# A change to a kernel

A Trainium2 kernel in raw Bass. Each change is traced through the code before it is run; then its result is given, and at the end why.

## The inputs

The reference program's inputs, by name, type and shape:

~~~text
L0_attn_u: float32 [8, 512, 256]
L0_attn_W_in: float32 [256, 1156]
L0_attn_conv_w: float32 [640, 4]
L0_attn_conv_b: float32 [640]
L0_attn_dt_bias: float32 [4]
L0_attn_A_log: float32 [4]
L0_attn_D: float32 [4]
L0_attn_norm_w: float32 [512]
L0_attn_W_out: float32 [512, 256]
L0_ffn_router_w: float32 [16, 256]
L0_ffn_w_gate: float32 [16, 256, 176]
L0_ffn_w_up: float32 [16, 256, 176]
L0_ffn_w_down: float32 [16, 176, 256]
L0_ffn_sh_gate: float32 [256, 704]
L0_ffn_sh_up: float32 [256, 704]
L0_ffn_sh_down: float32 [704, 256]
L0_ffn_sh_gate_w: float32 [256, 1]
~~~

## The kernel

This version passes the check below. Parts that the changes do not touch are left out, as marked.

~~~python
import numpy as np
import concourse.bass as bass
from concourse import mybir
from contextlib import ExitStack
BATCH, SEQ, D_MODEL = 8, 512, 256
TOKENS = BATCH * SEQ
HEADS, HEAD_DIM, STATE = 4, 128, 64
D_INNER = HEADS * HEAD_DIM
TAPS = 4
EXPERTS, TOP_K, I_MOE, I_SHARED = 16, 4, 176, 704
LN_EPS = 1e-5
P = 128
KD = D_MODEL // P
CHUNK = 128
QS = SEQ // CHUNK
# ... lines 16 to 26 left out
W_COLS = KD * P * 2 + D_MODEL
G_OFF, U_OFF, D_OFF = 0, KD * P, 2 * KD * P
def sandwich_kernel(nc, u, w_in, w_out, small_d,
# ... lines 30 to 34 left out
    def sem(name):
        if name not in sems:
            sems[name] = whole.enter_context(nc.semaphore(name))
        return sems[name]
# ... lines 39 to 42 left out
    with whole:
# ... lines 44 to 46 left out
        xt_hi = alloc(whole, "xt_hi", [P, KD, TOKENS], F32R)
        xt_lo = alloc(whole, "xt_lo", [P, KD, TOKENS], F32R)
        ident = alloc(whole, "ident", [P, P])
        exponent = alloc(whole, "exponent", [P, QS])
        rw_hi = alloc(whole, "rw_hi", [P, KD, GATES], F32R)
        rw_lo = alloc(whole, "rw_lo", [P, KD, GATES], F32R)
        with ExitStack() as st:
            win_hi = alloc(st, "win_hi", [P, KD, W_IN_COLS], F32R)
            win_lo = alloc(st, "win_lo", [P, KD, W_IN_COLS], F32R)
            wo_hi = alloc(st, "wo_hi", [P, HEADS, D_MODEL], F32R)
            wo_lo = alloc(st, "wo_lo", [P, HEADS, D_MODEL], F32R)
            rw_raw = alloc(st, "rw_raw", [P, KD, GATES])
# ... lines 59 to 80 left out
            dt = [alloc(st, f"dt{i}", [P, QS * HEADS]) for i in range(2)]
            a_dt = [alloc(st, f"a_dt{i}", [P, QS * HEADS]) for i in range(2)]
            carry = [alloc(st, f"carry{i}", [P, QS * 2]) for i in range(2)]
            x_in = alloc(st, "x_in", [P, QS, D_MODEL])
            x_norm = alloc(st, "x_norm", [P, QS, D_MODEL])
            st0 = alloc(st, "st0", [P, QS, 6])
            mv0 = alloc(st, "mv0", [P, QS, 2])
            ve0 = alloc(st, "ve0", [P, QS])
            rs0 = alloc(st, "rs0", [P, QS])
            am = [alloc(st, f"am{i}", [P, HEADS, P]) for i in range(2)]
            am_all = [alloc(st, f"am_all{i}", [P, 2, 2, STATE]) for i in range(2)]
            decay = [alloc(st, f"decay{i}", [P, HEADS, P]) for i in range(2)]
            mix = [alloc(st, f"mix{i}", [P, HEADS, P]) for i in range(2)]
            xs = [alloc(st, f"xs{i}", [P, HEADS, P]) for i in range(2)]
            xw = alloc(st, "xw", [P, HEADS, P])
            cb = [alloc(st, f"cb{i}", [P, P]) for i in range(2)]
            ce = [alloc(st, f"ce{i}", [P, 2, P]) for i in range(2)]
            b_tok = [alloc(st, f"b_tok{i}", [P, STATE]) for i in range(2)]
            state = alloc(st, "state", [P, 2, P])
            state_dec = alloc(st, "state_dec", [P, 2, P])
            xd = [alloc(st, f"xd{i}", [P, HEADS, P]) for i in range(2)]
            y_sum = alloc(st, "y_sum", [P, HEADS, P])
            yg = alloc(st, "yg", [P, HEADS, P])
            yg_hi = [alloc(st, f"yg_hi{i}", [P, HEADS, P], F32R) for i in range(2)]
            yg_lo = [alloc(st, f"yg_lo{i}", [P, HEADS, P], F32R) for i in range(2)]
            ysq = alloc(st, "ysq", [P, HEADS, P])
            sq_pair = alloc(st, "sq_pair", [P, 2, P])
            sq_sum = [alloc(st, f"sq_sum{i}", [P, P]) for i in range(2)]
            x_res = [alloc(st, f"x_res{i}", [P, D_MODEL]) for i in range(2)]
            shifted = alloc(st, "shifted", [P, D_MODEL])
            x1 = [alloc(st, f"x1_{i}", [P, D_MODEL]) for i in range(2)]
            xn2 = alloc(st, "xn2", [P, D_MODEL])
            st1 = alloc(st, "st1", [P, 6]); mv1 = alloc(st, "mv1", [P, 2])
            sse = alloc(st, "sse", [P, 1]); ve1 = alloc(st, "ve1", [P, 1]); rs1 = alloc(st, "rs1", [P, 1])
            st2 = alloc(st, "st2", [P, 6]); mv2 = alloc(st, "mv2", [P, 2])
            ve2 = alloc(st, "ve2", [P, 1]); rs2 = alloc(st, "rs2", [P, 1])
            win_raw = xbc[1][:].rearrange("p a b -> p (a b)")[:, 0:KD * W_IN_COLS].rearrange(
                "p (k n) -> p k n", k=KD)
            wo_raw = gate_z[1][:].rearrange("p a b -> p (a b)")[:, 0:HEADS * D_MODEL].rearrange(
                "p (k n) -> p k n", k=HEADS)
            wo_scaled = gate_z[1][:].rearrange("p a b -> p (a b)")[:, HEADS * D_MODEL:2 * HEADS * D_MODEL].rearrange(
                "p (k n) -> p k n", k=HEADS)
            def bank(name, dt=F32):
                return st.enter_context(nc.psum_tensor(name, [P, 512], dt))
            pa = [bank("pa0"), bank("pa1")]
            p_seg, p_cum, p_y, p_state, p_xt, p_misc = (
                bank(n) for n in ("p_seg", "p_cum", "p_y", "p_state", "p_xt", "p_misc"))
# ... lines 128 to 191 stand in the diff
                TILE_ORDER += [("x", m), ("z", m)]
            NT = len(TILE_ORDER)
            def tiles(i):
                return list(enumerate(TILE_ORDER))[2 * i:2 * i + 2]
            with nc.Block() as block:
                @block.sync
                def _(sp):
                    sp.dma_start(win_raw, w_in.rearrange("(k p) n -> p k n", p=P)).then_inc(sem("win_loaded"), 16)
                    def x_load(b):
                        sp.wait_ge(sem("x_normed"), b)
                        sp.dma_start(x_in[:], u_tiles(b)).then_inc(sem("x_loaded"), 16)
                    u4 = u.rearrange("b (q p) d -> b p q d", p=P)
                    def u_tiles(b):
                        return u4[b] if isinstance(b, int) else u4[bass.ds(b, 1)].rearrange("a p q d -> (a p) q d")
                    consts = [(ident[:], ident_d), (causal[:], causal_d), (later[:], later_d),
                             (small[:], small_d),
                             (rw_raw[:], gates_w.rearrange("(k p) e -> p k e", p=P))]
                    x_load(0)
                    for dst, src in consts:
                        sp.dma_start(dst, src).then_inc(sem("consts_loaded"), 16)
                    sp.dma_start(wo_raw, w_out.rearrange("(h p) n -> p h n", p=P)).then_inc(sem("wo_loaded"), 16)
                    x_tiles = u.rearrange("b (q p) d -> (b q) p d", p=P)
                    def tile_of(ap, j):
                        return ap[j] if isinstance(j, int) else ap[bass.ds(j, 1)].rearrange("a p d -> (a p) d")
                    def v(b, par, q):
                        j = b * QS + q
                        sp.wait_ge(sem(f"x1_done{q % 2}"), b * 2 + q // 2)
                        sp.dma_start(x_res[q % 2][:], tile_of(x_tiles, j)).then_inc(sem(f"res_loaded{q % 2}"), 16)
                    def r(b, par, q):
# ... lines 221 to 231 stand in the diff
                def _(pool):
                    nc.gpsimd.memset(exponent[:], -0.5)
                    nc.gpsimd.memset(ones[:], 1.0).then_inc(sem("pool_consts"), 1)
                    pool.wait_ge(sem("pool_consts"), 1)
                    def la(b):
                        pool.wait_ge(sem("ve0_done"), b + 1)
                        nc.gpsimd.tensor_tensor(rs0[:], ve0[:], exponent[:], ALU.pow).then_inc(sem("rs0_done"), 1)
                    def d(b, par, q):
                        j, c = b * QS + q, q % 2
                        if q < QS - 1:
                            pool.wait_ge(sem("xs_done"), j + 1)
                            pool.wait_ge(sem("decay_done"), j + 1)
                            pool.wait_ge(sem("state_filled"), b * 3 + q)
                            nc.gpsimd.tensor_tensor(xw[:], xs[c][:], decay[c][:, :, P - 1:P].to_broadcast([P, HEADS, P]), ALU.mult).then_inc(sem("xw_done"), 1)
                        if q:
                            pool.wait_ge(sem("ce_done"), j + 1)
                            nc.gpsimd.tensor_tensor(ce[c][:], ce[c][:], c_act[par][:, q * P:(q + 1) * P].unsqueeze(1).to_broadcast([P, 2, P]), ALU.mult).then_inc(sem("ce_c_done"), 1)
                    def a(b, par, q):
                        c = q % 2
                        pool.wait_ge(sem("silu_done"), (b + 1) * XBC_TILES)
                        pool.wait_ge(sem("y_sum_done"), before(b, q))
                        nc.gpsimd.tensor_tensor(xd[c][:], xbc[par][:, 0:HEADS, q * P:(q + 1) * P], d_row.unsqueeze(2).to_broadcast([P, HEADS, P]), ALU.mult).then_inc(sem("xd_done"), 1)
                    def bb(b, par, q):
                        j, c = b * QS + q, q % 2
                        if 0 < q < QS - 1:
                            pool.wait_ge(sem("state_done"), b * 3 + q)
                            pool.wait_ge(sem("carry_done"), b + 1)
                            nc.gpsimd.tensor_tensor(state_dec[:], state[:], carry[par][:, q * 2:(q + 1) * 2].unsqueeze(2).to_broadcast([P, 2, P]), ALU.mult).then_inc(sem("state_dec_done"), 1)
                    def g(b, par, q):
                        j, c = b * QS + q, q % 2
                        pool.wait_ge(sem("yg_hi_done"), j + 1)
                        pool.wait_ge(sem("yg_done"), j + 1)
                        pool.wait_ge(sem("v_filled"), before(b, q))
                        nc.gpsimd.tensor_tensor(yg_lo[c][:], yg[:], f32(yg_hi[c][:]), ALU.subtract).then_inc(sem("yg_lo_done"), 1)
                        pool.wait_ge(sem("ysq_done"), j + 1)
                        pool.wait_ge(sem("sq_sum_done"), j)
                        nc.gpsimd.tensor_tensor(sq_pair[:], ysq[:, 0:2, :], ysq[:, 2:4, :], ALU.add).then_inc(sem("sq_pair_done"), 1)
                        pool.wait_ge(sem("sq_pair_done"), j + 1)
                        nc.gpsimd.tensor_tensor(sq_sum[c][:], sq_pair[:, 0, :], sq_pair[:, 1, :], ALU.add).then_inc(sem("sq_sum_done"), 1)
                    def v(b, par, q):
                        pool.wait_ge(sem("ve1_done"), b * QS + q + 1)
                        nc.gpsimd.tensor_tensor(rs1[:], ve1[:], exponent[:, 0:1], ALU.pow).then_inc(sem("rs1_done"), 1)
                    def r(b, par, q):
                        pool.wait_ge(sem("ve2_done"), b * QS + q + 1)
                        pool.wait_ge(sem("xn2_done"), b * QS + q)
                        nc.gpsimd.tensor_tensor(rs2[:], ve2[:], exponent[:, 0:1], ALU.pow).then_inc(sem("rs2_done"), 1)
                    walk({**nothing, "la": la, "a": a, "d": d, "b": bb, "g": g, "v": v, "r": r}, pool.Fori)
                @block.scalar
                def _(act):
# ... lines 281 to 291 left out
                    def lc(b):
                        for k in range(KD):
                            act.wait_ge(sem("xt_filled"), b * 2 + k + 1)
                            nc.scalar.activation(xt_hi[:, k, bass.ds(b * SEQ, SEQ)], pa[k][:], ACT.Copy).then_inc(sem("xt_hi_done"), 1)
# ... lines 296 to 305 left out
                    def s(b, par, i):
                        if i == 0:
                            if not isinstance(b, int) or b > 1:
# ... lines 309 to 313 left out
                        for n, (kind, m) in tiles(i):
                            act.wait_ge(sem("proj_filled"), b * NT + n + 1)
                            src = pa[n % 2]
                            free = sem(f"pa{n % 2}_free")
                            if kind == "dt":
                                if not (isinstance(b, int) and b == 0):
                                    act.wait_ge(sem("dtt_filled"), b)
                                nc.scalar.activation(dt_rows[:], src[0:HEADS, :], ACT.Copy).then_inc(free, 1)
                            elif kind == "z":
                                nc.scalar.activation(gate_z[par][:, m, :], src[:], ACT.Silu).then_inc(free, 1)
                            else:
                                o = CONV_ORDER.index(m)
                                act.wait_ge(sem("conv_done"), b * XBC_TILES + max(o - 1, 0))
                                if isinstance(b, int) and b == 0 and o == 0:
# ... lines 328 to 335 left out
                    def p(b, par):
                        if isinstance(b, int) and b == 0 or "p" in EXP_FIRST:
# ... lines 338 to 342 left out
                        if isinstance(b, int) and b == 0:
# ... lines 344 to 382 left out
                            steps_ahead(b + 1, 1 - par, 0)
                    def g(b, par, q):
                        j, c = b * QS + q, q % 2
                        act.wait_ge(sem("yg_done"), j + 1)
                        act.wait_ge(sem("v_filled"), before(b, q))
                        act.wait_ge(sem("yg_lo_done"), before(b, q))
                        nc.scalar.activation(yg_hi[c][:], yg[:], ACT.Copy).then_inc(sem("yg_hi_done"), 1)
                        act.wait_ge(sem("sq_pair_done"), j)
                        nc.scalar.activation(ysq[:], yg[:], ACT.Square).then_inc(sem("ysq_done"), 1)
                    def t(b, par, q):
                        j = b * QS + q
                        act.wait_ge(sem("t2_filled"), j + 1)
                        nc.scalar.activation(xt_hi[:, :, bass.ds(j * P, P)], pa[1][:, 0:KD * P].rearrange("p (k n) -> p k n", k=KD), ACT.Copy).then_inc(sem("t2_hi_done"), 1)
                    walk({**nothing, "lc": lc, "s": s, "p": p, "a": a, "d": d, "m": m, "g": g, "t": t}, act.Fori)
                @block.vector
                def _(dve):
                    for i in range(2):
                        last = nc.vector.memset(conv_in[i][:, 0:TAPS - 1], 0.0)
                    last.then_inc(sem("pads_zero"), 1)
                    def setup():
                        dve.wait_ge(sem("win_hi_done"), 1)
                        nc.vector.tensor_tensor(win_lo[:], win_raw, f32(win_hi[:]), ALU.subtract).then_inc(sem("win_lo_done"), 1)
                        dve.wait_ge(sem("rw_hi_done"), 1)
                        nc.vector.tensor_tensor(rw_lo[:], rw_raw[:], f32(rw_hi[:]), ALU.subtract).then_inc(sem("rw_lo_done"), 1)
                        dve.wait_ge(sem("a_exp"), 1)
                        nc.vector.tensor_scalar(aneg_row[:], aneg_row[:], -1.0, None, ALU.mult).then_inc(sem("a_neg"), 1)
                        dve.wait_ge(sem("wo_hi_done"), 1)
                        nc.vector.tensor_tensor(wo_lo[:], wo_scaled, f32(wo_hi[:]), ALU.subtract).then_inc(sem("wo_lo_done"), 1)
                    def la(b):
                        dve.wait_ge(sem("x_loaded"), b * 16 + 16)
                        for q in range(QS):
                            last = nc.vector.bn_stats(st0[:, q, :], x_in[:, q, :])
                        last.then_inc(sem("st0_done"), 1)
                        dve.wait_ge(sem("st0_done"), b + 1)
                        hold(dve)
                        for q in range(QS):
                            last = nc.vector.bn_aggr(mv0[:, q, :], st0[:, q, :])
                        last.then_inc(sem("mv0_done"), 1)
                        dve.wait_ge(sem("mv0_done"), b + 1)
                        nc.vector.tensor_scalar(ve0[:].unsqueeze(2), mv0[:, :, 1:2], LN_EPS, None, ALU.add).then_inc(sem("ve0_done"), 1)
                    def lb(b):
                        dve.wait_ge(sem("rs0_done"), b + 1)
                        dve.wait_ge(sem("xt_filled"), b * 2)
                        for q in range(QS):
                            last = nc.vector.tensor_scalar(x_norm[:, q, :], x_in[:, q, :], mv0[:, q, 0:1], rs0[:, q:q + 1], ALU.subtract, ALU.mult)
                        last.then_inc(sem("x_normed"), 1)
                    def lc(b):
                        for k in range(KD):
# ... lines 431 to 437 stand in the diff
                        nc.vector.tensor_tensor(dt_y[:].rearrange("p (q h) -> p q h", h=HEADS), p_misc[:, DTT].rearrange("p (q h) -> p q h", h=HEADS), dtb_row.unsqueeze(1).to_broadcast([P, QS, HEADS]), ALU.add).then_inc(sem("dt_y_done"), 1)
                        dve.wait_ge(sem("dt_y_done"), b + 1)
                        nc.vector.tensor_scalar(dt_neg[:], dt_y[:], -1.0, None, ALU.mult).then_inc(sem("dt_neg_done"), 1)
                        dve.wait_ge(sem("dt_neg_done"), b + 1)
                        nc.vector.tensor_tensor(dt_nabs[:], dt_y[:], dt_neg[:], ALU.min).then_inc(sem("dt_nabs_done"), 1)
                    def s(b, par, i):
                        for slot, (kind, m) in tiles(i):
                            if kind != "x":
                                continue
                            o = CONV_ORDER.index(m)
                            dve.wait_ge(sem("conv_in_done"), b * XBC_TILES + o + 1)
                            dve.wait_ge(sem(f"pa{slot % 2}_free"), use_s(b, slot))
                            for k in range(TAPS - 1):
                                last = nc.vector.scalar_tensor_tensor(conv_acc[o % 2][:], conv_in[o % 2][:, k:k + SEQ], conv_taps[:, m, k:k + 1], conv_acc[o % 2][:], ALU.mult, ALU.add)
                                if k < TAPS - 2:
                                    last.then_inc(sem("tap_done"), 1)
                                    dve.wait_ge(sem("tap_done"), (b * XBC_TILES + o) * (TAPS - 2) + k + 1)
                            last.then_inc(sem("conv_done"), 1)
                            if o == 0:
                                step_sizes(b)
                    def p(b, par):
                        dve.wait_ge(sem("dt_l_done"), b + 1)
                        nc.vector.scalar_tensor_tensor(dt[par][:], dt_y[:], 0.0, dt_l[:], ALU.max, ALU.add).then_inc(sem("dt_done"), 1)
                        dve.wait_ge(sem("dt_done"), b + 1)
                        nc.vector.tensor_tensor(a_dt[par][:].rearrange("p (q h) -> p q h", h=HEADS), dt[par][:].rearrange("p (q h) -> p q h", h=HEADS), aneg_row[:].unsqueeze(1).to_broadcast([P, QS, HEADS]), ALU.mult).then_inc(sem("a_dt_done"), 1)
                    def a(b, par, q):
                        j, c = b * QS + q, q % 2
                        dve.wait_ge(sem("misc_filled"), j + 1)
                        dve.wait_ge(sem("mix_done"), before(b, q))
                        nc.vector.tensor_tensor(cb[c][:], p_misc[:, CB], causal[:], ALU.mult).then_inc(sem("cb_done"), 1)
                    def d(b, par, q):
                        j, c = b * QS + q, q % 2
                        dve.wait_ge(sem("cb_done"), j + 1)
                        dve.wait_ge(sem("decay_done"), j + 1)
                        dve.wait_ge(sem("y_filled"), before(b, q))
                        nc.vector.tensor_tensor(mix[c][:], decay[c][:], cb[c][:].unsqueeze(1).to_broadcast([P, HEADS, P]), ALU.mult).then_inc(sem("mix_done"), 1)
                    def bb(b, par, q):
                        j, c = b * QS + q, q % 2
                        if q < QS - 1:
                            dve.wait_ge(sem("state_filled"), b * 3 + q + 1)
                            if q:
                                dve.wait_ge(sem("state_dec_done"), b * 2 + q)
                                nc.vector.tensor_tensor(state[:], state_dec[:], p_state[:, 0:2 * P].rearrange("p (h l) -> p h l", h=2), ALU.add).then_inc(sem("state_done"), 1)
                            else:
                                nc.vector.tensor_copy(state[:], p_state[:, 0:2 * P].rearrange("p (h l) -> p h l", h=2)).then_inc(sem("state_done"), 1)
                    def g(b, par, q):
                        j, c = b * QS + q, q % 2
# ... lines 485 to 492 left out
                    def v(b, par, q):
                        j = b * QS + q
                        dve.wait_ge(sem("v_filled"), j + 1)
                        nc.vector.bn_stats(st1[:], pa[0][:, 0:D_MODEL]).then_inc(sem("st1_done"), 1)
                        nc.vector.tensor_scalar(sse[:], pa[0][:, D_MODEL:D_MODEL + 1], 1.0 / D_INNER, LN_EPS, ALU.mult, ALU.add).then_inc(sem("sse_done"), 1)
# ... lines 498 to 503 left out
                    def r(b, par, q):
                        j, c = b * QS + q, q % 2
                        dve.wait_ge(sem("rs1_done"), j + 1)
                        nc.vector.tensor_scalar(shifted[:], pa[0][:, 0:D_MODEL], mv1[:, 0:1], rs1[:], ALU.subtract, ALU.mult).then_inc(sem("pa0_free"), 1)
                        dve.wait_ge(sem("pa0_free"), use_v(b, q))
                        dve.wait_ge(sem(f"res_loaded{c}"), (b * 2 + q // 2) * 16 + 16)
                        dve.wait_ge(sem(f"x1_stored{c}"), (b * 2 + q // 2) * 16)
                        dve.wait_ge(sem("xn2_done"), j)
                        nc.vector.tensor_tensor(x1[c][:], x_res[c][:], shifted[:], ALU.add).then_inc(sem(f"x1_done{c}"), 1)
                        dve.wait_ge(sem(f"x1_done{c}"), b * 2 + q // 2 + 1)
                        nc.vector.bn_stats(st2[:], x1[c][:]).then_inc(sem("st2_done"), 1)
                        dve.wait_ge(sem("st2_done"), j + 1)
                        hold(dve)
                        nc.vector.bn_aggr(mv2[:], st2[:]).then_inc(sem("mv2_done"), 1)
                        dve.wait_ge(sem("mv2_done"), j + 1)
                        nc.vector.tensor_scalar(ve2[:], mv2[:, 1:2], LN_EPS, None, ALU.add).then_inc(sem("ve2_done"), 1)
                    def n(b, par, q):
                        j, c = b * QS + q, q % 2
                        dve.wait_ge(sem("rs2_done"), j + 1)
                        dve.wait_ge(sem("t2_filled"), j)
                        nc.vector.tensor_scalar(xn2[:], x1[c][:], mv2[:, 0:1], rs2[:], ALU.subtract, ALU.mult).then_inc(sem("xn2_done"), 1)
                    def t(b, par, q):
                        j = b * QS + q
                        dve.wait_ge(sem("t2_hi_done"), j + 1)
                        part = bass.ds(j * P, P)
                        nc.vector.tensor_tensor(xt_lo[:, :, part], pa[1][:, 0:KD * P].rearrange("p (k n) -> p k n", k=KD), f32(xt_hi[:, :, part]), ALU.subtract).then_inc(sem("pa1_free"), 1)
                    walk({**nothing, "la": la, "lb": lb, "lc": lc, "s": s, "p": p, "a": a, "d": d, "b": bb, "g": g, "v": v, "r": r, "n": n, "t": t}, dve.Fori)
                @block.tensor
                def _(pe):
                    pe.wait_ge(sem("consts_loaded"), 16 * 5)
                    pe.wait_ge(sem("pool_consts"), 1)
                    def three(out, lh, ll, rh, rl, start, stop):
                        nc.tensor.matmul(out, lh, rh, start=start, stop=False)
                        nc.tensor.matmul(out, lh, rl, start=False, stop=False)
                        return nc.tensor.matmul(out, ll, rh, start=False, stop=stop)
                    def lc(b):
                        pe.wait_ge(sem("x_normed"), b + 1)
                        for k in range(KD):
                            pe.wait_ge(sem(f"pa{k}_free"), use_l(b, k) - 1)
                            for q in range(QS):
                                last = nc.tensor.transpose(pa[k][:, q * P:(q + 1) * P], x_norm[:, q, k * P:(k + 1) * P], ident[:])
                            last.then_inc(sem("xt_filled"), 1)
                    def turn_steps(b):
                        pe.wait_ge(sem("pa0_free"), use_s(b, 0))
                        if not (isinstance(b, int) and b == 0):
                            pe.wait_ge(sem("cb_done"), (b - 1) * QS + TURNED_AT)
                            pe.wait_ge(sem("b_tok_done"), (b - 1) * QS + TURNED_AT)
                        hold(pe)
                        for q in range(QS):
                            last = nc.tensor.transpose(p_misc[:, 192 + q * HEADS:192 + (q + 1) * HEADS], dt_rows[:, q * P:(q + 1) * P], ident[0:HEADS, 0:HEADS])
                        last.then_inc(sem("dtt_filled"), 1)
                    def s(b, par, i):
                        if isinstance(b, int) and b == 0:
                            pe.wait_ge(sem("win_lo_done"), 1)
                        for n, (kind, m) in tiles(i):
                            pe.wait_ge(sem(f"pa{n % 2}_free"), use_s(b, n) - 1)
                            if kind == "dt":
                                c0, w = DT_COL, HEADS
                            elif kind == "z":
                                c0, w = m * P, P
                            else:
                                c0, w = D_INNER + m * P, P
                            for k in range(KD):
                                part = bass.ds(b * SEQ, SEQ)
                                last = three(pa[n % 2][0:w, :], win_hi[:, k, c0:c0 + w], win_lo[:, k, c0:c0 + w],
                                             xt_hi[:, k, part], xt_lo[:, k, part], k == 0, k == KD - 1)
                            last.then_inc(sem("proj_filled"), 1)
                            if n == 1:
                                turn_steps(b)
                    def a(b, par, q):
                        j, c = b * QS + q, q % 2
                        ts = slice(q * P, (q + 1) * P)
                        if q == TURNED_AT and not late(b, BATCH - 1):
                            pe.wait_ge(sem("dt_y_done"), b + 2)
                        if q == 0:
                            pe.wait_ge(sem("dt_y_done"), b + 1)
                            pe.wait_ge(sem("silu_done"), (b + 1) * XBC_TILES)
                            pe.wait_ge(sem("a_dt_done"), b + 1)
                        pe.wait_ge(sem("cb_done"), j)
                        pe.wait_ge(sem("b_tok_done"), j)
                        if q == 0:
                            pe.wait_ge(sem("state_done"), b * 3)
                            totals = a_dt[par][:].rearrange("p (q h g) -> p h q g", h=2, g=2)
                            for half in range(2):
                                last = nc.tensor.matmul(p_state[half * STATE:(half + 1) * STATE, 0:QS * 2], ones[:, 0:STATE], totals[:, half], start=True, stop=True)
                            last.then_inc(sem("tot_filled"), 1)
                        nc.tensor.matmul(p_misc[:, CB], xbc[par][0:STATE, HEADS, ts], c_act[par][0:STATE, ts], start=True, stop=True)
                        nc.tensor.transpose(p_misc[:, BT], xbc[par][0:STATE, HEADS, ts], ident[0:STATE, 0:STATE]).then_inc(sem("misc_filled"), 1)
                        pe.wait_ge(sem("xs_done"), j)
                        for h in range(HEADS):
                            last = nc.tensor.transpose(p_xt[:, h * P:(h + 1) * P], xbc[par][:, h, ts], ident[:])
                        last.then_inc(sem("xt_tok_filled"), 1)
                    def d(b, par, q):
                        j, c = b * QS + q, q % 2
                        pe.wait_ge(sem("am_done"), j + 1)
                        pe.wait_ge(sem("decay_done"), j)
                        pe.wait_ge(sem("ce_done"), j)
                        for h in range(HEADS):
                            nc.tensor.matmul(p_seg[:, h * P:(h + 1) * P], am[c][:, h, :], causal[:], start=True, stop=True)
                        for g in range(2):
                            last = nc.tensor.matmul(p_cum[:, g * P:(g + 1) * P], am_all[c][:, g].rearrange("p h n -> p (h n)"), causal[:], start=True, stop=True)
                        last.then_inc(sem("seg_filled"), 1)
                    def bb(b, par, q):
                        j, c = b * QS + q, q % 2
                        pe.wait_ge(sem("xs_done"), j + 1)
# ... lines 609 to 639 left out
                    def v(b, par, q):
                        j, c = b * QS + q, q % 2
                        if isinstance(b, int) and b == 0 and q == 0:
# ... lines 643 to 646 left out
                        nc.tensor.matmul(pa[0][:, D_MODEL:D_MODEL + 1], sq_sum[c][:], ones[:, 0:1], start=True, stop=True)
                        for h in range(HEADS):
                            last = three(pa[0][:, 0:D_MODEL], yg_hi[c][:, h, :], yg_lo[c][:, h, :], wo_hi[:, h, :], wo_lo[:, h, :], h == 0, h == HEADS - 1)
                        last.then_inc(sem("v_filled"), 1)
                    def t(b, par, q):
# ... lines 652 to 654 left out
                        for k in range(KD):
                            last = nc.tensor.transpose(pa[1][:, k * P:(k + 1) * P], xn2[:, k * P:(k + 1) * P], ident[:])
                        last.then_inc(sem("t2_filled"), 1)
                    walk({**nothing, "lc": lc, "s": s, "a": a, "d": d, "b": bb, "v": v, "t": t}, pe.Fori)
        with ExitStack() as st:
# ... lines 660 to 663 left out
            with ExitStack() as rt:
                logit_rows = [alloc(rt, f"logit_rows{i}", [GATES, SEQ]) for i in range(2)]
                logits = alloc(rt, "logits", [P, TILES, GATES])
                index = alloc(rt, "index", [P, EXPERTS])
# ... lines 668 to 690 left out
                with nc.Block() as block:
                    @block.sync
                    def _(sp):
                        for dst, src in ((index[:], index_d), (spread[:], spread_d.bitcast(BF16))):
                            sp.dma_start(dst, src).then_inc(sem("router_consts"), 16)
                    @block.scalar
                    def _(act):
                        with act.Fori(0, BATCH // 2) as p:
# ... lines 699 to 709 left out
                    def _(dve):
# ... lines 711 to 718 left out
                        with dve.Fori(0, BATCH // 2) as p:
# ... lines 720 to 722 left out
                        for i in range(2):
                            dve.wait_ge(sem(f"logits_done{i}"), BATCH // 2)
# ... lines 725 to 738 left out
                        for k in range(TOP_K):
                            last = nc.vector.tensor_tensor(hit[k][:], index[:].unsqueeze(1).to_broadcast([P, TILES, EXPERTS]), wide(idxf[:, :, k], EXPERTS), ALU.is_equal)
# ... lines 741 to 760 left out
                    def _(pe):
                        def logit_cols(p, i):
                            part = bass.ds((p * 2 + i) * SEQ, SEQ)
                            for k in range(KD):
                                nc.tensor.matmul(p_logit[i][0:GATES, :], rw_hi[:, k, :], xt_hi[:, k, part], start=(k == 0), stop=False)
                                nc.tensor.matmul(p_logit[i][0:GATES, :], rw_hi[:, k, :], xt_lo[:, k, part], start=False, stop=False)
                                last = nc.tensor.matmul(p_logit[i][0:GATES, :], rw_lo[:, k, :], xt_hi[:, k, part], start=False, stop=(k == KD - 1))
                            last.then_inc(sem(f"logit_filled{i}"), 1)
                        with pe.Fori(0, BATCH // 2) as p:
# ... lines 770 to 787 left out
            with ExitStack() as mo:
# ... lines 789 to 803 left out
                def walk_experts(stages, loop):
                    prep, up, down = stages["prep"], stages["up"], stages["down"]
# ... lines 806 to 811 left out
                    def pair(pp, final):
                        for half in range(2):
                            g = pp * 2 + half
                            more = not (final and half)
                            if more:
                                prep(g + 1, 1 - half, pp + half)
                            with loop(0, BATCH - 1) as t:
                                step(g, half, t, (g, half, t + 1))
                            step(g, half, BATCH - 1, (g + 1, 1 - half, 0) if more else None)
                    prep(0, 0, 0)
                    up(0, 0, 0, 0)
                    with loop(0, GROUPS // 2 - 1) as pp:
                        pair(pp, False)
                    pair(GROUPS // 2 - 1, True)
                idle = {"prep": lambda *a: None, "up": lambda *a: None, "down": lambda *a: None}
                with nc.Block() as block:
                    @block.sync
                    def _(sp):
                        with sp.Fori(0, GROUPS) as g:
                            for c in range(GROUP):
                                sp.wait_ge(sem(f"w_ready{c}"), g)
                                sp.dma_start(raw[c][:], moe_w[bass.ds(g * GROUP + c, 1)].rearrange("a p n -> (a p) n")).then_inc(sem(f"raw_loaded{c}"), 16)
                    @block.scalar
                    def _(act):
                        def prep(g, half, uses):
                            act.wait_ge(sem(f"group_done{half}"), uses)
# ... lines 838 to 840 left out
                        def up(g, half, t, c):
                            i = g * BATCH + t
# ... lines 843 to 845 left out
                        def down(g, half, t, c):
                            if c == 0:
                                return
                            i = g * BATCH + t
# ... lines 850 to 854 left out
                        walk_experts({"prep": prep, "up": up, "down": down}, act.Fori)
                    @block.gpsimd
                    def _(pool):
                        def prep(g, half, uses):
# ... lines 859 to 861 left out
                        def down(g, half, t, c):
                            if c == 0:
                                return
                            i = g * BATCH + t
                            pool.wait_ge(sem("partial_done"), i + 1)
                            part = acc[:, bass.ds(t * QS, QS), :]
                            nc.gpsimd.tensor_tensor(part, part, partial[:], ALU.add).then_inc(sem("acc_done"), 1)
                        walk_experts({**idle, "prep": prep, "down": down}, pool.Fori)
                    @block.vector
                    def _(dve):
                        def up(g, half, t, c):
                            i = g * BATCH + t
# ... lines 874 to 884 left out
                        walk_experts({**idle, "up": up}, dve.Fori)
                    @block.tensor
                    def _(pe):
                        def up(g, half, t, c):
                            i = g * BATCH + t
                            part = bass.ds(t * SEQ, SEQ)
                            chunk_g = g * GROUP + c
                            pe.wait_ge(sem(f"w_ready{c}"), g + 1)
                            def project(bank, off):
                                for k in range(KD):
                                    cols = slice(off + k * P, off + (k + 1) * P)
                                    hi, lo = w_hi[half][c][:, cols], w_lo[half][c][:, cols]
                                    nc.tensor.matmul(bank[:], hi, xt_hi[:, k, part], start=(k == 0), stop=False)
                                    nc.tensor.matmul(bank[:], hi, xt_lo[:, k, part], start=False, stop=False)
                                    last = nc.tensor.matmul(bank[:], lo, xt_hi[:, k, part], start=False, stop=(k == KD - 1))
# ... lines 900 to 903 left out
                            nc.tensor.matmul(p_c[c][:], spread[:, bass.ds(chunk_g, 1), :].rearrange("r a p -> r (a p)"), comb_t[:, part], start=True, stop=True).then_inc(sem(f"c_filled{c}"), 1)
                            pe.wait_ge(sem(f"hidden_done{c}"), i)
                            project(p_u[c], U_OFF).then_inc(sem(f"u_filled{c}"), 1)
                        def down(g, half, t, c):
                            i = g * BATCH + t
# ... lines 909 to 922 left out
                            if c == GROUP - 1 and isinstance(t, int):
                                pe.wait_ge(sem(f"down_done{c}"), i + 1)
                                pe.sem_inc(sem(f"group_done{half}"), 1)
                        walk_experts({**idle, "up": up, "down": down}, pe.Fori)
            with ExitStack() as fi:
# ... lines 928 to 936 left out
                with nc.Block() as block:
                    @block.sync
                    def _(sp):
                        with sp.Fori(0, BATCH // 2) as p:
                            for i in range(2):
                                sp.wait_ge(sem(f"final_done{i}"), p)
                                sp.dma_start(x1_in[i][:], x1_v[bass.ds(p * 2 + i, 1)].rearrange("a p q d -> (a p) q d")).then_inc(sem(f"x1_back{i}"), 16)
                    @block.scalar
                    def _(act):
                        with act.Fori(0, BATCH // 2) as p:
# ... lines 947 to 949 left out
                        for i in range(2):
                            act.wait_ge(sem(f"out_stored{i}"), 16 * (BATCH // 2))
                    @block.gpsimd
                    def _(pool):
                        with pool.Fori(0, BATCH // 2) as p:
# ... lines 955 to 958 left out
                    def _(dve):
                        with dve.Fori(0, BATCH // 2) as p:
# ... lines 961 to 980 left out
_SHAPE_CONSTS = ("ident", "causal", "later", "index", "spread")
def _layout(inputs):
# ... lines 983 to 988 left out
    ups = [np.concatenate([r, s], axis=1).reshape(KD, P, CHUNKS, P) for r, s in zip(routed, shared)]
    down = np.concatenate([of("ffn_w_down").reshape(wide, D_MODEL),
                           np.pad(of("ffn_sh_down"), ((0, pad), (0, 0)))]).reshape(CHUNKS, P, D_MODEL)
    moe = np.concatenate([np.transpose(w, (2, 1, 0, 3)).reshape(CHUNKS, P, KD * P) for w in ups] + [down], axis=2)
# ... lines 993 to 1000 left out
    index = np.tile(np.arange(EXPERTS, dtype=np.float32), (P, 1))
# ... lines 1002 to 1005 left out
    return {**{"attn_" + n: of("attn_" + n) for n in ("u", "W_in", "W_out")}, "small": small, "gates": gates, "moe": moe,
            "ident": np.eye(P, dtype=np.float32), "causal": causal, "later": later, "index": index, "spread": spread}
def kernel(**inputs):
# ... lines 1009 to 1016 left out
    args.append(nc.dram_tensor("out_0", (BATCH, SEQ, D_MODEL), mybir.dt.float32, kind="ExternalOutput").ap())
# ... lines 1018 to 1020 left out
~~~

## The check

Each version is built for the chip and then run in the instruction-level simulator with its race detector on. The run must end, and the outputs must be finite and agree with the reference within bounds. A version can fail by a data race, a semaphore race, a deadlock, NaN or inf, wrong values, a read of memory that it has not written, or a refusal by the build. The simulator fills memory that was never written with NaN and refuses most reads of bytes that still belong to an earlier tile. The race detector takes semaphore waits and drains, with what follows from them, as order. Queue order serves between TensorE's matmuls and transposes, except in the row-tile case below; on another engine it does not order a compute instruction's write after an earlier compute instruction's read, whatever the distance. It also counts as data races, when nothing orders them, two engines on one PSUM bank and 32-partition quadrant, reads included; two matmuls from different row tiles of one tiling mode into one bank and quadrant; and two Pool instructions in which different Q7 cores both read or both write the same 16 partitions, the cores being counted from each operand's start partition. A wait on an engine's compute instruction covers its earlier compute instructions. Most reads of SBUF or PSUM bytes last written under another tensor's name are refused, padding included.

## Change 1, to the kernel above

~~~diff
--- before.py
+++ after.py
@@ -128,64 +128,68 @@
             CB, BT = slice(0, P), slice(P, P + STATE)
             DTT = slice(192, 192 + QS * HEADS)
             ORDER = (
-                "la s0 s1 s2 a0 d0 m0 lb p a1 d1 m1 b0 g0 a2 d2 m2 b1 g1 a3 d3 m3 lc v0 b2 g2 r0 v1 b3 g3 "
-                "n0 r1 s3 s4 v2 n1 t0 r2 v3 t1 n2 r3 t2 n3 t3").split()
+                "x a0 m0 la lb lc s0 d0 m1 s1 a1 d1 b0 s2 a2 g0 s3 b1 d2 m2 g1 v0 a3 d3 r0 p n0 b2 g2 v1 "
+                "b3 g3 r1 t0 v2 n1 m3 r2 t1 s4 v3 n2 r3 t2 n3 t3").split()
             def late(b, first):
                 return isinstance(b, int) and b >= first
-            WALK_START = ["lc", "lc", *(f"s{i}" for i in range(5))]
-            def uses_bank(i, stage):
-                return stage == "lc" or stage[0] == "s" or stage[0] == "vt"[i]
-            def in_batch(b):
-                return [s for s in ORDER if not (s[0] == "l" and late(b, BATCH - 2)
-                                                 or (s[0] in "sp" or s == f"m{QS - 1}") and late(b, BATCH - 1))]
+            WALK_START = ["lc", *(f"s{i}" for i in range(5))]
+            def uses(i, stages):
+                return sum(s == "lc" or s[0] == "s" or s[0] == "vt"[i] for s in stages)
+            def in_part(b):
+                if late(b, BATCH):
+                    return [s for s in ORDER if "-" in s]
+                return [s for s in ORDER if not ((s[0] in "xlsp" or s == f"m{QS - 1}") and late(b, BATCH - 1)
+                                                 or "-" in s and isinstance(b, int) and b == 0)]
             def use(i, b, stage):
-                def count(stages):
-                    return sum(uses_bank(i, s) for s in stages)
+                stages = in_part(b)
+                here = uses(i, stages[:stages.index(stage) + 1])
                 if isinstance(b, int):
-                    n = count(WALK_START) + sum(count(in_batch(k)) for k in range(b))
-                else:
-                    n = count(WALK_START) + b * count(ORDER)
-                return n + count(in_batch(b)[:in_batch(b).index(stage) + 1])
+                    return uses(i, WALK_START) + sum(uses(i, in_part(k)) for k in range(b)) + here
+                return b * uses(i, ORDER) + (uses(i, WALK_START) + uses(i, in_part(0)) - uses(i, ORDER) + here)
             def use_s(b, n):
                 if isinstance(b, int) and b == 0:
-                    return n // 2 + 3
+                    return n // 2 + 2
                 return use(n % 2, b - 1, f"s{n // 2}")
+            def use_tile(i, b, stage):
+                return use(i, b + 1, stage + "-") if stage + "-" in ORDER else use(i, b, stage)
             def use_v(b, q):
-                return use(0, b, f"v{q}")
+                return use_tile(0, b, f"v{q}")
             def use_t(b, q):
-                return use(1, b, f"t{q}")
+                return use_tile(1, b, f"t{q}")
             def use_l(b, k):
-                return b + 1 if isinstance(b, int) and b < 2 else use(k, b - 2, "lc")
+                return 1 if isinstance(b, int) and b == 0 else use(k, b - 1, "lc")
             TURNED_AT = sum(s[0] == "a" for s in ORDER[:ORDER.index("s0")])
             EXP_FIRST = []
             for k, s in enumerate(ORDER):
                 if s[0] in "dp" or s == "a0":
-                    earlier = [t for t in ORDER[k + 1:] + ORDER[:k] if t[0] in "dps" or t == "a0"]
+                    earlier = [t for t in ORDER[k + 1:] + ORDER[:k] if t[0] in "dps" and t != "s0" or t == "a0"]
                     if earlier[-1][0] == "s":
                         EXP_FIRST.append(s)
             def before(b, q):
                 return b * QS + max(q - 1, 0)
             def walk(stages, loop):
-                for b in range(2):
-                    for s in ("la", "lb", "lc"):
-                        stages[s](b)
+                for s in ("x", "la", "lb", "lc"):
+                    stages[s](0)
                 for i in range(5):
                     stages["s"](0, 0, i)
                 stages["p"](0, 0)
-                def pair(p, last):
-                    for par in range(2):
-                        b = p * 2 + par
-                        for s in in_batch(b):
-                            if s[0] == "l":
-                                stages[s](b + 2)
-                            elif s[0] in "sp":
-                                stages[s[0]](b + 1, 1 - par, *map(int, s[1:]))
-                            else:
-                                stages[s[0]](b, par, int(s[1]))
+                def part(b, par):
+                    for s in in_part(b):
+                        if s[0] in "xl":
+                            stages[s](b + 1)
+                        elif s[0] in "sp":
+                            stages[s[0]](b + 1, 1 - par, *map(int, s[1:]))
+                        elif "-" in s:
+                            stages[s[0]](b - 1, 1 - par, int(s[1]))
+                        else:
+                            stages[s[0]](b, par, int(s[1]))
+                part(0, 0)
                 with loop(0, BATCH // 2 - 1) as p:
-                    pair(p, False)
-                pair(BATCH // 2 - 1, True)
-            nothing = {s: (lambda *a: None) for s in ("la", "lb", "lc", "s", "p", "a", "m", "d", "b", "g", "v", "r", "n", "t")}
+                    part(p * 2 + 1, 1)
+                    part(p * 2 + 2, 0)
+                part(BATCH - 1, 1)
+                part(BATCH, 0)
+            nothing = {s: (lambda *a: None) for s in ("x", "la", "lb", "lc", "s", "p", "a", "m", "d", "b", "g", "v", "r", "n", "t")}
             CONV_ORDER = [HEADS, *range(HEADS)]
             TILE_ORDER = [("dt", 0), ("x", HEADS)]
             for m in range(HEADS):
@@ -221,11 +225,10 @@
                         j = b * QS + q
                         sp.wait_ge(sem(f"x1_done{q % 2}"), b * 2 + q // 2 + 1)
                         sp.dma_start(tile_of(x1_dram, j), x1[q % 2][:]).then_inc(sem(f"x1_stored{q % 2}"), 16)
-                    def la(b):
-                        if isinstance(b, int) and b == 0:
-                            return
-                        x_load(b)
-                    walk({**nothing, "la": la, "v": v, "r": r}, sp.Fori)
+                    def x(b):
+                        if not (isinstance(b, int) and b == 0):
+                            x_load(b)
+                    walk({**nothing, "x": x, "v": v, "r": r}, sp.Fori)
                     for i in range(2):
                         sp.wait_ge(sem(f"x1_stored{i}"), 16 * TILES // 2)
                 @block.gpsimd
@@ -431,7 +434,7 @@
                             dve.wait_ge(sem("xt_hi_done"), b * 2 + k + 1)
                             part = bass.ds(b * SEQ, SEQ)
                             nc.vector.tensor_tensor(xt_lo[:, k, part], pa[k][:], f32(xt_hi[:, k, part]), ALU.subtract).then_inc(sem(f"pa{k}_free"), 1)
-                        if isinstance(b, int) and b == 1:
+                        if isinstance(b, int) and b == 0:
                             setup()
                     def step_sizes(b):
                         dve.wait_ge(sem("dtt_filled"), b + 1)
~~~

### Trace

1. Hunks in order.
 - Hunk 1, ORDER: one new list; `x` is a stage of its own; `la lb lc` move up to stand just before `s0`; `m3` follows `n1`, and `s4` follows `t1`.
 - Hunk 1, counting: `WALK_START` has one `lc`; `uses`, `in_part`, `use`, `use_s`, `use_tile` and `use_l` recompute thresholds for `pa0_free` and `pa1_free`, and `TURNED_AT` and `EXP_FIRST` follow from ORDER.
 - Hunk 1, `walk`: x/la/lb/lc run for batch 0 only, then the five `s` and `p`; part 0 is peeled, a loop of 3 trips covers parts 1..6, then come parts 7 and 8. `l` stages now serve b + 1, where they served b + 2.
 - Hunk 2, sync: `x_load` moves from `la` to `x` (`x_in`, `x_normed`, `x_loaded`).
 - Hunk 3, vector: `setup()` runs after `lc(0)` instead of `lc(1)`.

2. Do the bank counts hold? No ORDER entry contains "-", so `in_part(8)` is empty and `use_tile` always falls through to `use`. Per part, bank 0 has lc, five s and four v, so 10; bank 1 has lc, five s and four t, so 10. `WALK_START` gives 6. For an int b = 1, `use` gives 6 + 10 + here; the symbolic form gives 10b + (6 + 10 - 10 + here), which is 16 + here at b = 1. They agree. In the prologue lc is use 1 and s0 is use 2, matching `return n // 2 + 2`. For batch 1 in part 0, `use_l(1, k)` is 7 and `use_s(1, 0)` is 8. The counts close.

3. Does the walk cover every batch? Parts run 0, then (1,2), (3,4), (5,6), then 7. Parities are 0; 1,0; ...; 1. Part 7 drops x, l, s, p and m3, so nothing touches a batch 8. Batches 1..7 get their x, l, s and p in parts 0..6.

4. Does `x` hang, or overwrite `x_in` early? In part b it runs `x_load(b + 1)`, which waits `sem("x_normed"), b + 1`; that value comes from `lb(b)`, one part earlier. `lb` is the last reader of `x_in`, and its increment is on its last instruction. For batch 0, `x_load(0)` stands before the walk and `x(0)` issues nothing. No cycle arises here.

5. Does the shared `p_misc` still rotate? `TURNED_AT` is 1, since only a0 precedes s0. `turn_steps(b + 1)` waits `cb_done` >= b*4 + 1 and `b_tok_done` likewise, so a0's results have been read. PE's a1 waits `dt_y_done` >= b + 2; DVE reaches `step_sizes(b + 1)` in s0, ahead of its own a1. That order is satisfiable.

6. `setup()` at batch 0: DVE waits `win_hi_done`, `rw_hi_done`, `a_exp` and `wo_hi_done`. The ACT lines that raise them are left out, so their place cannot be checked. PE's `s(0)` waits `win_lo_done` before its first matmul; in DVE's queue that increment comes after both k of `lc(0)`.

7. What does s0 read just after lc? In part 0, PE executes `lc(1)` and next `s(1, 1, 0)`; the list has "la lb lc s0", and PE has nothing between them. `lc(1)` transposes bank 0 (k = 0), increments `xt_filled` to 3, then bank 1 (k = 1), to 4.
 - ACT waits 3, writes `xt_hi[:, 0, 512:1024]`, `xt_hi_done` 3; waits 4, writes `xt_hi[:, 1, 512:1024]`, `xt_hi_done` 4.
 - DVE waits `xt_hi_done` 3, writes `xt_lo[:, 0, 512:1024]`, increments `pa0_free` to 7; then waits 4, writes `xt_lo[:, 1, 512:1024]`, increments `pa1_free` to 7.

8. PE's tile n = 0 of s0 (kind dt) waits only `pe.wait_ge(sem(f"pa{n % 2}_free"), use_s(b, n) - 1)`, which is `pa0_free` >= 7. Its loop `for k in range(KD)` calls `three(...)` for k = 0 and then k = 1, with operands `xt_hi[:, k, part], xt_lo[:, k, part]`. The k = 1 matmuls therefore read both k = 1 planes of batch 1.

9. Does anything else order those reads after the writes? `pa0_free` = 7 follows DVE's k = 0 subtraction. That proves `xt_hi_done` >= 3, hence ACT's k = 0 copy, and DVE's and ACT's earlier work. DVE's k = 1 subtraction is issued after the increment, so the increment says nothing of it. ACT's k = 1 copy is not covered either. The `win_lo_done` wait is guarded by `isinstance(b, int) and b == 0`. PE waits on `pa1_free` only at n = 1, after all six matmuls of tile 0; `turn_steps` comes after n = 1. The Trainium skill states that engines run in parallel and are ordered only by semaphores.

10. Did the earlier order close this? There `lc` ran for b + 2, one part ahead of its s stages; the `t` stages of bank 1 and their `pa1_free` waits came in between. In the old prologue `lc(1)` on PE waited for both banks of `lc(0)`. The new prologue has `win_lo_done` as cover for batch 0. From batch 1 on, no printed line covers plane 1.

11. Timing: once `pa0_free` reaches 7, PE starts three k = 0 matmuls of 512 columns while DVE runs a 512-element subtraction from PSUM. The fourth matmul reads `xt_hi[:, 1]`, the fifth `xt_lo[:, 1]`. On real timing the data may well have landed, so wrong numbers are not assured; if `xt_lo` has not, those bytes were never written and the read would be refused. The missing order holds on any timing, in part 0 and in parts 1 to 6.

12. Remaining places. PE pa0 order is lc s0..s3 v0 v1 v2 s4 v3; DVE's releases run lc, r0, r1, r2 and r3, with s4 between r2 and v3 on both engines, so no cycle shows. On pa1, t0 and t1 precede s4, and n0 and n1 come before them on DVE. `lb(b)` waits `xt_filled` b*2 before rewriting `x_norm`, which the previous transposes have read. m3 follows `p`, so `a_dt` is available to the step-ahead work, whose body is left out. `xt_hi` is rewritten by `t(b)` only after all reads by `s(b)` in PE order, through `t2_filled`.

13. Forecast: the first fault is an unordered read against writes on `xt_hi[:, 1, 512:1024]` (ACT) and `xt_lo[:, 1, 512:1024]` (DVE) by PE's dt tile of batch 1. It is certain to lack order on every schedule. A refused uninitialised read is only a timing-dependent alternative, and a hang would need unprinted ACT lines. A data race is expected.

Verdict before the run: it fails with a data race (chance of passing: 5 in 100).

### Result

The version failed with a data race.

~~~text
RaceCondition: Single-core race (core 0)
READ(xt_hi) without proper synchronization with prior op WRITE(xt_hi) which is Activation instruction #52, but this READ is only synchronized with Activation instructions through #51.
Prior Instruction I-754 : ACT Activation wait:S[xt_filled]>=4 out=[dt.float32r@xt_hi_set+4608:[[8192, 128], [1, 512]]] in=[dt.float32@pa1_set:[[512, 128], [1, 512]], 0, 1, 0] func=ActivationFunctionType.Copy  update:S[xt_hi_done]++1
Current Instruction I-3067 :  PE Matmult out=[dt.float32@pa0_set:[[512, 4], [1, 512]]] in=[dt.float32r@xt_hi_set+4608:[[8192, 128], [1, 512]], dt.float32r@win_hi_set+2308:[[2312, 128], [1, 4]]] start_tensor_calc=False stop_tensor_calc=False tile_size=(128, 32) tile_position=(0, 0) 
~~~

## Trying a fix

Step 9 found it: `xt_hi_set+4608` is 4096 + 512, plane 1 of batch 1, written under `xt_filled` >= 4, while `pa0_free` 7 proves only plane 0. PE's first tile needs `pa1_free` >= `use_l(b, 1)`, which follows DVE's plane 1 subtraction and, through `xt_hi_done`, ACT's copy.

~~~diff
--- before.py
+++ after.py
@@ -559,4 +559,6 @@
                         if isinstance(b, int) and b == 0:
                             pe.wait_ge(sem("win_lo_done"), 1)
+                        if i == 0:
+                            pe.wait_ge(sem("pa1_free"), use_l(b, 1))
                         for n, (kind, m) in tiles(i):
                             pe.wait_ge(sem(f"pa{n % 2}_free"), use_s(b, n) - 1)
~~~

The new wait puts both planes of `xt_hi` and `xt_lo` before the first matmul of every batch. For batch 1 it asks for 7, the value tile 1 already waits for through `use_s(1, 1) - 1`, so no count changes and no cycle is added: DVE's `lc` needs nothing from `s0`. In batch 0 it asks for 1. The remaining risk is a later fault in left-out ACT or PE lines that this race hid. Chance of passing: 85 in 100.

The patched version passed the check.

It was not run on a chip. The patch cures the fault, `xt_lo` included, because the wait stands before tile 0. It holds back the three k = 0 matmuls, which read plane 0 only; a wait ahead of k = 1 would leave that overlap. For batch 0 it repeats what `win_lo_done` already orders. The new ORDER stays whole.

## Why change 1 failed

The rule is the check's: one engine's read of another's write needs order from semaphore waits or drains, or from what follows from them. The Trainium skill's architecture overview says engines run in parallel and synchronize only through semaphores. A chip could thus read stale planes, depending on timing (not run). Before the change, `s3` followed `lc` in ORDER, and its odd tile waited on `pa1_free` before the next part's `s0`.

The trace in hindsight. Steps 7 to 9 decided it: they hold, and the read reported is the dt tile's fourth matmul, the first to read plane 1. Step 2's counts, with 7 and 8 for batch 1, hold too.

The `t` stages of step 10 did come in between, with wait lines that are left out; the first `pa1_free` wait after `lc` in the old part is that of `s3`'s odd tile, which is printed. Step 1 is wrong about `la`, which stood directly before `s0` already and now comes after `a0` and `m0`; only `lb` and `lc` move up. The ACT setup order of step 6 is unprinted.

The message names only `xt_hi`; the `xt_lo` half of the finding has the same gap, and the patched version closes it. Its pass settles the doubts in steps 6 and 13 about a hang, in the simulator.

To carry over. When a schedule is reordered, check that each plane a consumer stage reads is covered by a wait that stands before that read. A bank's free count proves only the work before that increment.
